# A change to a kernel

A Trainium2 kernel in raw Bass. Each change is traced through the code before it is run; then its result is given, and at the end why.

## The inputs

From the reference program:

~~~python
kernel_name = 'mk_cond_seq_d4_seqx_r8_67f8dc'
~~~

The reference program's inputs, by name, type and shape:

~~~text
x: float32 [32, 128, 128]
cond_1024: float32 [32, 128]
mask_BxSxSx11_ik0: int32 [32, 128, 128, 11]
L0_cond_W_mod: float32 [128, 768]
L0_cond_b_mod: float32 [768]
L0_cond_W_qkv: float32 [128, 3072]
L0_cond_W_out: float32 [1024, 128]
L0_cond_b_out: float32 [128]
L0_cond_W1: float32 [128, 512]
L0_cond_b1: float32 [512]
L0_cond_W2: float32 [512, 128]
L0_cond_b2: float32 [128]
L1_cond_norm1_w: float32 [128]
L1_cond_film1_w: float32 [128, 256]
L1_cond_film1_b: float32 [256]
L1_cond_q_w: float32 [128, 128]
L1_cond_q_b: float32 [128]
L1_cond_k_w: float32 [128, 128]
L1_cond_k_b: float32 [128]
L1_cond_v_w: float32 [128, 128]
L1_cond_v_b: float32 [128]
L1_cond_proj_w: float32 [128, 128]
L1_cond_proj_b: float32 [128]
L1_cond_norm2_w: float32 [128]
L1_cond_film2_w: float32 [128, 256]
L1_cond_film2_b: float32 [256]
L1_cond_mlp_w1: float32 [128, 512]
L1_cond_mlp_b1: float32 [512]
L1_cond_mlp_w2: float32 [512, 128]
L1_cond_mlp_b2: float32 [128]
L2_cond_W_ada: float32 [128, 768]
L2_cond_b_ada: float32 [768]
L2_cond_Wq: float32 [128, 128]
L2_cond_bq: float32 [128]
L2_cond_Wk: float32 [128, 128]
L2_cond_bk: float32 [128]
L2_cond_Wv: float32 [128, 128]
L2_cond_bv: float32 [128]
L2_cond_Wo: float32 [128, 128]
L2_cond_bo: float32 [128]
L2_cond_W1: float32 [128, 512]
L2_cond_b1: float32 [512]
L2_cond_W2: float32 [512, 128]
L2_cond_b2: float32 [128]
L3_cond_W_self: float32 [128, 256]
L3_cond_b_self: float32 [128]
L3_cond_w_bias: float32 [11]
L3_cond_b_bias: float32 []
L3_cond_Wq: float32 [2, 128, 128]
L3_cond_bq: float32 [2, 128]
L3_cond_Wk: float32 [2, 128, 128]
L3_cond_bk: float32 [2, 128]
L3_cond_Wout: float32 [2, 16, 8, 128]
L3_cond_bout: float32 [2, 128]
~~~

## The kernel

This version passes the check below. Parts that the changes do not touch are left out, as marked.

~~~python
from contextlib import ExitStack
import concourse.bass as bass
from concourse import mybir
F32 = mybir.dt.float32
I32 = mybir.dt.int32
ALU = mybir.AluOpType
ACT = mybir.ActivationFunctionType
AX = mybir.AxisListType
D = 128
B = 32
G = 4
NG = B // G
T = G * D
H0, DH0 = 16, 64
C0 = H0 * DH0 // D
H2, DH2 = 16, 8
FF = 4
NK3 = 20
# ... lines 19 to 31 left out
ROW = {}
_n = 0
for _name, _k in BIAS_ROWS:
    ROW[_name] = _n
    _n += _k
NROWS = _n
NMOD = 16
# ... lines 39 to 41 left out
UA = 2 * C0
UB = 1 + G * H2 // 4
NJ = 2 * G
# ... lines 45 to 67 stand in the diff
        return self.full_sems[self.at[use][0]]
    def free_sem(self, use):
        return self.free_sems[self.at[use][0]]
    def count(self, it, use):
        b, n = self.at[use]
        return it * self.per[b] + n
    def empty(self, it, use):
        return self.free_sem(use), self.count(it, use) + 1
    def full(self, it, use):
        return self.full_sem(use), self.count(it, use) + 1
    def drained(self, it, use):
        return self.free_sem(use), self.count(it, use) + 2
    def last_in_banks(self, uses):
        return {self.at[u][0]: u for u in uses}.values()
class Count:
    def __init__(self, nc, ctx, name, per):
        self.sem = ctx.enter_context(nc.semaphore(name))
        self.per = per
    def nth(self, it, n):
        return self.sem, it * self.per + n + 1
class Chain:
    def __init__(self, nc, ctx, name, per):
        self.sem = ctx.enter_context(nc.semaphore(name))
        self.per = per
# ... lines 92 to 99 left out
        for _ in range(follow):
            next(front)
            done += 1
    for _ in range(FRONT_STEPS - done):
# ... lines 104 to 107 left out
    for _ in stream:
        pass
def build(nc, t, out):
    front_uses = []
# ... lines 112 to 131 stand in the diff
        def sem(name):
            return ctx.enter_context(nc.semaphore(name))
        def count(name, per):
            return Count(nc, ctx, name, per)
        def flat(ap):
            return ap.rearrange("p a b -> p (a b)")
        def wide(ap, n):
            p, a = ap.shape
            return ap.unsqueeze(2).to_broadcast([p, a, n])
        def tok(b):
            return slice(b * D, (b + 1) * D)
        w_qkv = sb("w_qkv", [D, 3 * H0 * DH0])
        w_out = sb("w_out", [D, C0, D])
        w_up = sb("w_up", [D, 3, FF * D])
# ... lines 146 to 149 left out
        col = sb("col", [D, NROWS])
        condT = sb("condT", [D, 2, B])
        mod = sb("mod", [D, NMOD, B + G])
        bout3 = sb("bout3", [D, 1])
        ident = sb("ident", [D, D])
# ... lines 155 to 167 left out
        fq = sb("fq", [D, 2, T])
# ... lines 169 to 171 left out
        w_mod = fattnT[:, 0:4, :].rearrange("p c (k d) -> p (c k) d", d=D)
        w3_raw = fattnT[:, 4:6, :].rearrange("p c (k d) -> p (c k) d", d=D)
        bias_rows = fattnT[0:NROWS, 6, 0:D]
        cond_raw = fattnT[0:B, 6, D:2 * D]
        cond = fattnT[0:B, 6, 2 * D:4 * D].rearrange("p (a d) -> p a d", a=2)
# ... lines 177 to 180 left out
        frsum = sb("frsum", [D, UA, 4])
        frinv = sb("frinv", [D, UA, 4])
# ... lines 183 to 192 left out
        hT = sb("hT", [D, T])
        qk = sb("qk", [D, 2, T])
        oT = sb("oT", [D, T])
        yT = sb("yT", [D, T])
        hid = sb("hid", [D, FF, T])
        v1 = sb("v1", [D, G, D])
        prob_space = sb("prob_space", [D, 2 * NP, T])
        probs = prob_space[:, 0:NP, :].rearrange("p s (i k) -> p s i k", i=4)
        probsT = prob_space[:, NP:2 * NP, :].rearrange("p s (i k) -> p s i k", i=4)
# ... lines 202 to 205 left out
        km = km_space[:, 0:4, :]
# ... lines 207 to 217 left out
        k3 = sb("k3", [D, 2, G * NK3])
        vbd = sb("vbd", [HC * NK3, 3, G, 2, D])
        nmax3 = sb("nmax3", [D, NJ, H3])
        rsum3 = sb("rsum3", [D, NJ, H3])
        rinv3 = sb("rinv3", [D, NJ, H3])
        p3 = flat(prob_space[:, 0:5, :]).rearrange("p (j h m) -> p j h m", j=NJ, h=H3)
# ... lines 224 to 226 left out
        kbd = flat(km_space[:, :, :]).rearrange("p (d b h m) -> p d b h m", d=2, b=G, h=H3)
# ... lines 228 to 241 stand in the diff
        consts_ready = sem("consts_ready")
# ... lines 243 to 256 left out
        frinv_ready = count("frinv_ready", UA)
# ... lines 258 to 275 left out
        shifted3 = count("shifted3", NJ)
        exp3_ready = count("exp3_ready", NJ)
        rinv3_ready = count("rinv3_ready", NJ)
        normed3 = count("normed3", NJ)
# ... lines 280 to 359 left out
        def _(pool):
# ... lines 361 to 387 left out
            def front(g):
                for s in range(ATT_STEPS):
                    if 0 <= s - 3 < UA:
# ... lines 391 to 408 stand in the diff
                        pool.wait_ge(adj_loaded, (g + 1) * (16 * (1 + G)))
                    if p >= 2:
                        pool.wait_ge(*adj_summed.nth(g, p - 2))
                    pool.tensor_tensor(held[:, 1:2], half[:, 0:1], half[:, 1:2], ALU.mult)
                    src = (adj1 if d else adj0)[:, e0 * L3:(e0 + n) * L3].rearrange("p (e l) -> p e l", l=L3)
                    f = edge_views(p, adjf)
                    pool.tensor_copy(f, src).then_inc(adjf_ready.sem, 1)
                    pool.wait_ge(*adjf_ready.nth(g, p))
                    wl = wlab[0:f.shape[0], :].unsqueeze(1).to_broadcast([f.shape[0], n, L3])
                    pool.tensor_tensor(edge_views(p, adjw), f, wl, ALU.mult).then_inc(adjw_ready.sem, 1)
                def rsqrt(k):
                    pool.wait_ge(*var_ready.nth(g, k - 1))
                    pool.tensor_tensor(rstd[:, 1, :], veps[:, 1, :], half[:, :], ALU.pow).then_inc(rstd_ready.sem, 1)
                def norm(u):
# ... lines 423 to 485 stand in the diff
            run(pool, lambda: front_rsqrt(0), front, back)
        @block.scalar
        def _(act):
# ... lines 489 to 503 left out
            def front(g):
                for s in range(ATT_STEPS):
                    if s % 2 == 0 and s // 2 < C0:
# ... lines 507 to 509 left out
                        for r in range(2):
                            rows = slice(r * DH0, (r + 1) * DH0)
                            ins = act.activation(fk[rows, c % 2, r, :], ps[rows, :], ACT.Copy)
                        ins.then_inc(FM.free_sem(f"k_{c}"), 1)
                    if 0 <= s - 2 < UA:
                        u = s - 2
                        act.wait_ge(*fmax_ready.nth(g, u))
                        if u >= NP:
                            act.wait_ge(*FT.full(g, u - NP))
                        ps = FS.bank(u)
                        for i in range(4):
# ... lines 521 to 535 stand in the diff
                    ps = M.bank(use)
                    act.activation(dst, ps[:, :], ACT.Identity, bias=col[:, b:b + 1]).then_inc(M.free_sem(use), 1)
# ... lines 538 to 571 stand in the diff
                yield
                yield
# ... lines 574 to 581 stand in the diff
                        exps(s + 1)
                    if 2 <= s <= UB:
# ... lines 584 to 590 left out
                act.activation(x3T, ps[:, :], ACT.Copy).then_inc(M.free_sem("xt3"), 1)
                yield
                yield
# ... lines 594 to 609 stand in the diff
            run(act, lambda: None, front, back)
        @block.tensor
        def _(pe):
            pe.wait_ge(consts_ready, 1)
# ... lines 614 to 630 stand in the diff
            def turn(ring, g, use, src):
                pe.wait_ge(*ring.empty(g, use))
                ps = ring.bank(use)
# ... lines 634 to 636 left out
            def front_norm(g, ring, ring_g):
                pe.wait_ge(*fz_ready.nth(g, 0))
                turn(ring, ring_g, "ln0", fz)
            def front(g):
                def linear(use, w):
                    pe.wait_ge(*FM.empty(g, use))
                    ps = FM.bank(use)
                    pe.matmul(ps[:, :], w, fhT[:, :], start=True, stop=True).then_inc(FM.full_sem(use), 1)
                for s in range(ATT_STEPS):
# ... lines 646 to 656 left out
                    if 0 <= s - 2 < UA:
# ... lines 658 to 662 left out
                        pe.wait_ge(*FS.empty(g, u))
                        ps = FS.bank(u)
                        for i in range(2):
                            b = 2 * (u % 2) + i
# ... lines 667 to 682 stand in the diff
                        ps = FM.bank(f"a_{c}")
                        for b in range(G):
                            for r in range(2):
                                u = 2 * c + b // 2
# ... lines 687 to 706 stand in the diff
            def back(g):
                def linear(use, terms):
                    pe.wait_ge(*M.empty(g, use))
                    ps = M.bank(use)
                    for i, (w, a) in enumerate(terms):
                        ins = pe.matmul(ps[:, :], w, a, start=(i == 0), stop=(i == len(terms) - 1))
# ... lines 713 to 729 stand in the diff
                    pe.wait_ge(*M.drained(g, use))
                    turn(M, g, turned, yT)
# ... lines 732 to 741 stand in the diff
                def token_values(l, w):
                    pe.wait_ge(*M.empty(g, f"v{l}"))
# ... lines 744 to 749 left out
                linear("q1", [(w_l1[:, 0, :], hT[:, :])])
                linear("k1", [(w_l1[:, 1, :], hT[:, :])])
                token_values(1, w_l1[:, 2, :])
# ... lines 753 to 767 stand in the diff
                for b in range(G):
                    ins = pe.matmul(ps[:, tok(b)], v1[:, b, :], probsT[:, 0, b, :], start=True, stop=True)
                ins.then_inc(M.full_sem("a1"), 1)
                yield
                pe.wait_ge(*M.drained(g, "a1"))
                yield from output("o1", "y1", [(w_l1[:, 3, :], oT[:, :])])
                yield from mlp(1)
# ... lines 775 to 781 stand in the diff
                for s in range(L2_STEPS):
                    if s < UB - 1:
                        b, strip = s // 4, s % 4
# ... lines 785 to 799 stand in the diff
                            pe.wait_ge(*M.empty(g, "a2"))
                            ps = M.bank("a2")
                        ps = M.bank("a2")
# ... lines 803 to 807 left out
                            ins.then_inc(M.full_sem("a2"), 1)
# ... lines 809 to 819 left out
                ins.then_inc(M.full_sem("adj"), 1)
# ... lines 821 to 837 left out
                ins.then_inc(M.full_sem("k3"), 1)
                yield
                for s in range(L3_STEPS):
                    if s < 3:
# ... lines 842 to 844 left out
                        for i in range(G // 2):
# ... lines 846 to 851 left out
                            ins.then_inc(M.full_sem(f"vbd_{s}_{i}"), 1)
                    if s < NJ:
# ... lines 854 to 876 stand in the diff
                            pe.wait_ge(*M.empty(g, "a3"))
                            ps = M.bank("a3")
                        else:
                            ps = M.bank("a3")
                        for c, (h0, nh) in enumerate(CH3):
                            rows = nh * NK3
# ... lines 883 to 885 left out
                            ins.then_inc(M.full_sem("a3"), 1)
# ... lines 887 to 895 left out
            run(pe, prologue, front, back)
        @block.vector
        def _(dve):
# ... lines 899 to 913 stand in the diff
                m = SCALE[k]
                if RMS[k]:
                    w = ROW["L1_cond_norm1_w"] + (k - 2)
# ... lines 917 to 952 left out
            def gate(dst, ps, bias, g_):
# ... lines 954 to 967 stand in the diff
                ps = ring.bank("ln0")
                modulate(fhT, ps, fmod[:, 1, :], fmod[:, 0, :]).then_inc(ring.free_sem("ln0"), 1)
            def front(g):
                for s in range(ATT_STEPS):
                    if s // 2 < C0:
                        c = s // 2
# ... lines 974 to 1004 stand in the diff
                gate(fyT, ps, ROW["L0_cond_b_out"], fmod[:, 2, :]).then_inc(FM.free_sem("o0"), 1)
                yield
                dve.wait_ge(x_res_in, g * 16 + 16)
                dve.wait_ge(*FM.full(g, "y0"))
                ps = FM.bank("y0")
                dve.tensor_tensor(flat(x[:, :, :]), ps[:, :], flat(x_res[:, :, :]), ALU.add).then_inc(FM.free_sem("y0"), 1)
                yield
            def back(g):
# ... lines 1013 to 1018 stand in the diff
                    dve.wait_ge(*M.full(g, f"ln{k}"))
                    ps = M.bank(f"ln{k}")
                    modulate(hT, ps, gmod[:, SCALE[k], :], gmod[:, SHIFT[k], :]).then_inc(M.free_sem(f"ln{k}"), 1)
                    yield
# ... lines 1023 to 1030 left out
                def output(use, turned, bias):
# ... lines 1032 to 1038 left out
                    dve.wait_ge(*M.full(g, turned))
                    ps = M.bank(turned)
                    dve.tensor_tensor(flat(x[:, :, :]), ps[:, :], flat(x[:, :, :]), ALU.add).then_inc(M.free_sem(turned), 1)
# ... lines 1042 to 1059 stand in the diff
                    dve.wait_ge(*adjw_ready.nth(g, p))
# ... lines 1061 to 1072 stand in the diff
                dve.wait_ge(*dve_chain.last(g))
# ... lines 1074 to 1080 stand in the diff
                    dve.wait_ge(*M.full(g, "v1"))
                    ps = M.bank("v1")
# ... lines 1083 to 1099 stand in the diff
                yield
                dve.wait_ge(*M.drained(g, "v2"))
# ... lines 1102 to 1118 left out
                dve.tensor_copy(edge0[:, :, 1, :], ps[:, 0:2 * G * NK3].rearrange("p (a e) -> p a e", a=2)).then_inc(M.free_sem("adj"), 1)
# ... lines 1120 to 1131 left out
                ins.then_inc(M.free_sem("sum3"), 1)
# ... lines 1133 to 1147 left out
                ins.then_inc(M.free_sem("k3"), 1)
                yield
                for s in range(L3_STEPS):
                    if s < 3:
                        rows = CH3[s][1] * NK3
                        mask = blk3[0:rows, s, :, :].rearrange("p h g -> p (h g)").unsqueeze(1).to_broadcast([rows, G, D])
                        for i in range(G // 2):
                            dve.wait_ge(*M.full(g, f"vbd_{s}_{i}"))
                            ps = M.bank(f"vbd_{s}_{i}")
                            dst = vbd[0:rows, s, 2 * i:2 * i + 2, :, :].rearrange("p b d g -> p (b d) g")
# ... lines 1158 to 1168 stand in the diff
                    if 0 <= s - 3 < NJ:
                        j = s - 3
                        dve.wait_ge(*exp3_ready.nth(g, j))
                        dve.tensor_reduce(rsum3[:, j, :], p3[:, j, :, :], AX.X, ALU.add).then_inc(dve_chain.sem, 1)
# ... lines 1173 to 1177 left out
                dve.scalar_tensor_tensor(yT[:, :], ps[:, :], bout3[:, 0:1], sT[:, :], ALU.add, ALU.add).then_inc(M.free_sem("a3"), 1)
# ... lines 1179 to 1184 left out
                dve.tensor_tensor(flat(x_out[:, :, :]), ps[:, :], flat(x[:, :, :]), ALU.add).then_inc(M.free_sem("y3"), 1)
                dve.wait_ge(*M.drained(g, "y3"))
# ... lines 1187 to 1194 stand in the diff
    import concourse.bacc as bacc
    from concourse.bass_utils import run_bass_kernel_spmd
# ... lines 1197 to 1207 left out
~~~

## The check

Each version is built for the chip and then run in the instruction-level simulator with its race detector on. The run must end, and the outputs must be finite and agree with the reference within bounds. A version can fail by a data race, a semaphore race, a deadlock, NaN or inf, wrong values, a read of memory that it has not written, or a refusal by the build. The simulator fills memory that was never written with NaN and refuses most reads of bytes that still belong to an earlier tile.

## Change 1, to the kernel above

~~~diff
--- before.py
+++ after.py
@@ -45,23 +45,28 @@
 NP = 4
 DVE_LINKS = 24
 PIECES = [(0, 0, 40), (0, 40, 40), (1, 0, 32), (1, 32, 32), (1, 64, 32), (1, 96, 32)]
-ATT_STEPS = UA + 5
-FRONT_STEPS = ATT_STEPS + 3
+ATT_STEPS = UA + 4
+FRONT_STEPS = 2 * ATT_STEPS + 4
 L2_STEPS = G * H2 // 4 + 3
 L3_STEPS = NJ + 5
-MLP_PLAN = [2, 1, 0, 0, 1, 0]
+MLP_PLAN = [1, 1, 1, 0, 1, 0]
 PLAN = (MLP_PLAN
-        + [2, 1, 1, 1, 0, 1, 0, 0] + MLP_PLAN
-        + [2, 1, 0, 0] + [1 if i % 4 == 1 else 0 for i in range(L2_STEPS)] + [0, 0] + [1, 0, 0, 0, 0, 0]
-        + [0, 0, 0, 0] + [0] * L3_STEPS + [0, 0])
-assert sum(PLAN) <= FRONT_STEPS, (sum(PLAN), FRONT_STEPS)
+        + [1, 1, 1, 1, 1, 1, 1, 1, 0, 0] + MLP_PLAN
+        + [1, 1, 1, 1] + [1 if i % 3 == 1 else 0 for i in range(L2_STEPS)] + [1, 0] + MLP_PLAN
+        + [1, 1, 1, 1] + [1, 1, 0] * 4 + [0] + [0, 0])
+assert sum(PLAN) < FRONT_STEPS
+def in_turn(uses, banks):
+    return [(use, banks[i % len(banks)]) for i, use in enumerate(uses)]
 class Ring:
     def __init__(self, nc, ctx, name, banks, uses, ps=None):
         self.ps = ps or [ctx.enter_context(nc.psum_tensor(f"{name}{i}", [D, T], F32)) for i in range(banks)]
         self.full_sems = [ctx.enter_context(nc.semaphore(f"{name}{i}_full")) for i in range(banks)]
         self.free_sems = [ctx.enter_context(nc.semaphore(f"{name}{i}_free")) for i in range(banks)]
-        self.at = {u: (i % banks, i // banks) for i, u in enumerate(uses)}
-        self.per = [len(range(b, len(uses), banks)) for b in range(banks)]
+        self.at = {}
+        self.per = [0] * banks
+        for use, bank in uses:
+            self.at[use] = (bank, self.per[bank])
+            self.per[bank] += 1
     def bank(self, use):
         return self.ps[self.at[use][0]]
     def full_sem(self, use):
@@ -112,20 +117,20 @@
     for s in range(ATT_STEPS):
         if s // 2 < C0:
             front_uses += [f"q_{s // 2}", f"k_{s // 2}"] if s % 2 == 0 else [f"v_{s // 2}"]
-        if s >= 6 and s % 2 == 0 and (s - 6) // 2 < C0:
-            front_uses.append(f"a_{(s - 6) // 2}")
-        if s == UA + 3:
+        if s >= 5 and s % 2 == 1 and (s - 5) // 2 < C0:
+            front_uses.append(f"a_{(s - 5) // 2}")
+        if s == UA + 2:
             front_uses.append("ln0")
     front_uses += ["o0", "y0"]
-    back_uses = []
-    for l in range(3):
-        if l == 1:
-            back_uses += ["ln2", "q1", "k1", "v1", "a1", "o1", "y1"]
-        if l == 2:
-            back_uses += ["ln4", "k2", "q2", "v2", "a2", "o2", "y2"]
-        back_uses += [f"ln{2 * l + 1}"] + [f"f{l}_{c}" for c in range(FF)] + [f"g{l}", f"z{l}"]
-    back_uses += ["adj", "xt3", "sum3", "self3", "q3_0", "q3_1", "k3"]
-    back_uses += [f"vbd_{c}_{i}" for c in range(3) for i in range(G // 2)] + ["a3", "y3"]
+    def mlp_uses(l):
+        return [f"ln{2 * l + 1}"] + [f"f{l}_{c}" for c in range(FF)] + [f"g{l}", f"z{l}"]
+    back_uses = in_turn(mlp_uses(0) + ["ln2", "q1", "k1", "v1", ("A", 0), ("T", 0), "a1", "o1", "y1"]
+                        + mlp_uses(1) + ["ln4", "k2", "q2", "v2"], range(4))
+    back_uses += [("a2", 0)] + in_turn([("T", u) for u in range(1, UB)], [1]) + in_turn([("A", u) for u in range(1, UB)], [2, 3])
+    back_uses += in_turn(["o2", "y2"] + mlp_uses(2) + ["adj", "xt3", "sum3", "self3", "q3_0", "q3_1", "k3"], range(4))
+    back_uses += in_turn([f"vbd_{c}_{i}" for c in range(3) for i in range(G // 2)], [0, 1])
+    back_uses += [("a3", 0)] + in_turn([("S3", j) for j in range(NJ)], [2]) + in_turn([("T3", j) for j in range(NJ)], [3])
+    back_uses += [("y3", 1)]
     with ExitStack() as ctx:
         def sb(name, shape, dt=F32):
             return ctx.enter_context(nc.sbuf_tensor(name, shape, dt))
@@ -228,14 +233,11 @@
         q3 = qk
         kvrep = flat(hid[:, :, :])[:, 0:G * H3 * NK3].rearrange("p (b h m) -> p b h m", b=G, h=H3)
         p3T = flat(hid[0:HC * NK3, :, :])[:, G * H3 * NK3:].rearrange("p (s c q) -> p s c q", s=2, c=3)
-        FM = Ring(nc, ctx, "front_misc", 2, front_uses)
-        FS = Ring(nc, ctx, "front_scores", 1, range(UA))
-        FT = Ring(nc, ctx, "front_probsT", 1, range(UA))
-        M = Ring(nc, ctx, "misc", 2, back_uses)
-        jobs = [("A", u) for u in range(UB)] + [("J", j) for j in range(NJ)]
-        S = Ring(nc, ctx, "scores", 1, jobs)
-        PT = Ring(nc, ctx, "probsT_ps", 1, jobs)
-        FIRST = Ring(nc, ctx, "first_norm", 1, ["ln0"], ps=[M.ps[0]])
+        FM = Ring(nc, ctx, "front_misc", 2, in_turn(front_uses, [0, 1]))
+        FS = Ring(nc, ctx, "front_scores", 1, in_turn(range(UA), [0]))
+        FT = Ring(nc, ctx, "front_probsT", 1, in_turn(range(UA), [0]))
+        M = Ring(nc, ctx, "back", 4, back_uses)
+        FIRST = Ring(nc, ctx, "first_norm", 1, [("ln0", 0)], ps=[M.ps[0]])
         weights_in = sem("weights_in")
         early_in = sem("early_in")
         pool_setup = sem("pool_setup")
@@ -391,18 +393,16 @@
                         pool.wait_ge(*frinv_ready.nth(g, s - 3))
                         p = fprobs[:, (s - 3) % NP, :, :]
                         pool.tensor_tensor(p, p, wide(frinv[:, s - 3, :], D), ALU.mult).then_inc(fnormed.sem, 1)
-                    if s == UA + 1:
+                    yield
+                    if s == UA:
                         front_rsqrt(g + 1)
                     yield
-                yield
-                yield
-                yield
+                for _ in range(4):
+                    yield
             def back(g):
-                tick = [0]
-                def edges():
-                    p = tick[0] - 1
-                    tick[0] += 1
-                    if not 0 <= p < len(PIECES):
+                def edges(tick):
+                    p = (tick - 1) // 2
+                    if tick % 2 == 0 or p >= len(PIECES):
                         return
                     d, e0, n = PIECES[p]
                     if p == 0:
@@ -423,63 +423,70 @@
                     pool.wait_ge(*rinv_ready.nth(g, u))
                     p = probs[:, u % NP, :, :]
                     pool.tensor_tensor(p, p, wide(rinv[:, u, :], D), ALU.mult).then_inc(normed.sem, 1)
-                def mlp(l):
-                    rsqrt(2 * l + 1)
-                    for _ in range(6):
-                        edges()
-                        yield
-                yield from mlp(0)
-                rsqrt(2)
-                for i in range(8):
-                    edges()
-                    if i == 3:
-                        norm(0)
-                    yield
-                yield from mlp(1)
-                rsqrt(4)
-                yield
-                yield
-                pool.wait_ge(*M.drained(g, "k2"))
-                for b in range(G):
+                def head_keys(b):
                     kb = qk[:, 1, tok(b)].unsqueeze(1).to_broadcast([D, 4, D])
                     pool.tensor_tensor(km[:, :, tok(b)], kb, wide(head4[:, :], D), ALU.mult).then_inc(km_ready.sem, 1)
-                yield
-                yield
-                for s in range(L2_STEPS):
-                    if 1 <= s <= UB - 1:
-                        norm(s)
-                    yield
-                yield
-                yield
-                yield from mlp(2)
-                yield
-                yield
-                yield
                 def block_keys(b):
                     for d in range(2):
                         kk = k3[:, d, b * NK3:(b + 1) * NK3].unsqueeze(1).to_broadcast([D, H3, NK3])
                         ins = pool.tensor_tensor(kbd[:, d, b, :, :], kk, wide(head16[:, :], NK3), ALU.mult)
                     ins.then_inc(kbd_ready.sem, 1)
+                def mlp(l):
+                    rsqrt(2 * l + 1)
+                    for _ in range(6):
+                        yield
+                def first_part():
+                    yield from mlp(0)
+                    rsqrt(2)
+                    for step in range(10):
+                        if step == 5:
+                            norm(0)
+                        yield
+                    yield from mlp(1)
+                for tick, _ in enumerate(first_part()):
+                    edges(tick)
+                    yield
+                rsqrt(4)
+                yield
+                yield
+                yield
+                pool.wait_ge(*M.drained(g, "k2"))
+                head_keys(0)
+                yield
+                for s in range(L2_STEPS):
+                    if 1 <= s <= UB - 1:
+                        norm(s)
+                    if s % 4 == 1 and s // 4 + 1 < G:
+                        head_keys(s // 4 + 1)
+                    yield
+                yield
+                yield
+                yield from mlp(2)
+                yield
+                yield
+                yield
                 pool.wait_ge(*M.drained(g, "k3"))
                 block_keys(0)
                 yield
                 pool.wait_ge(*bias_ready.nth(g, 0))
                 for s in range(L3_STEPS):
                     if s < NJ:
-                        pool.wait_ge(*S.drained(g, ("J", s)))
+                        pool.wait_ge(*M.drained(g, ("S3", s)))
                         b, d = s // 2, s % 2
                         nb = nbias[:, d, b * NK3:(b + 1) * NK3].unsqueeze(1).to_broadcast([D, H3, NK3])
                         pool.tensor_tensor(p3[:, s, :, :], p3[:, s, :, :], nb, ALU.add).then_inc(biased3.sem, 1)
                     if 0 <= s - 1 < NJ:
                         j = s - 1
                         pool.wait_ge(*max3_ready.nth(g, j))
-                        pool.tensor_tensor(p3[:, j, :, :], p3[:, j, :, :], wide(nmax3[:, j, :], NK3), ALU.add).then_inc(shifted3.sem, 1)
+                        pool.tensor_tensor(p3[:, j, :, :], p3[:, j, :, :], wide(nmax3[:, j, :], NK3),
+                                           ALU.add).then_inc(shifted3.sem, 1)
                     if s % 2 == 0 and s // 2 + 1 < G:
                         block_keys(s // 2 + 1)
                     if 0 <= s - 3 < NJ:
                         j = s - 3
                         pool.wait_ge(*rinv3_ready.nth(g, j))
-                        pool.tensor_tensor(p3[:, j, :, :], p3[:, j, :, :], wide(rinv3[:, j, :], NK3), ALU.mult).then_inc(normed3.sem, 1)
+                        pool.tensor_tensor(p3[:, j, :, :], p3[:, j, :, :], wide(rinv3[:, j, :], NK3),
+                                           ALU.mult).then_inc(normed3.sem, 1)
                     yield
                 yield
                 yield
@@ -521,15 +528,15 @@
                             ins = act.activation(fprobs[:, u % NP, i, :], ps[:, tok(i)], ACT.Exp,
                                                  bias=fnegmax[:, u, i:i + 1], accum_out=frsum[:, u, i:i + 1])
                         ins.then_inc(FS.free_sem(u), 1)
-                    if 0 <= s - 4 < UA:
-                        u = s - 4
+                    yield
+                    if 0 <= s - 3 < UA:
+                        u = s - 3
                         act.wait_ge(*FT.full(g, u))
                         ps = FT.bank(u)
                         act.activation(flat(fprobsT[:, u % NP, :, :]), ps[:, :], ACT.Copy).then_inc(FT.free_sem(u), 1)
                     yield
-                yield
-                yield
-                yield
+                for _ in range(4):
+                    yield
             def back(g):
                 def biased(use, dst, b):
                     act.wait_ge(*M.full(g, use))
@@ -538,34 +545,37 @@
                 def exps(u):
                     act.wait_ge(*max_ready.nth(g, u))
                     if u >= NP:
-                        act.wait_ge(*PT.full(g, ("A", u - NP)))
-                    ps = S.bank(("A", u))
+                        act.wait_ge(*M.full(g, ("T", u - NP)))
+                    ps = M.bank(("A", u))
                     for i in range(4):
                         ins = act.activation(probs[:, u % NP, i, :], ps[:, tok(i)], ACT.Exp,
                                              bias=negmax[:, u, i:i + 1], accum_out=rsum[:, u, i:i + 1])
-                    ins.then_inc(S.free_sem(("A", u)), 1)
+                    ins.then_inc(M.free_sem(("A", u)), 1)
                 def probs_out(u):
-                    act.wait_ge(*PT.full(g, ("A", u)))
-                    ps = PT.bank(("A", u))
-                    act.activation(flat(probsT[:, u % NP, :, :]), ps[:, :], ACT.Copy).then_inc(PT.free_sem(("A", u)), 1)
+                    act.wait_ge(*M.full(g, ("T", u)))
+                    ps = M.bank(("T", u))
+                    act.activation(flat(probsT[:, u % NP, :, :]), ps[:, :], ACT.Copy).then_inc(M.free_sem(("T", u)), 1)
                 def mlp(l, b1):
                     yield
                     yield
-                    for i in range(2):
-                        for c in range(2 * i, 2 * i + 2):
-                            act.wait_ge(*M.full(g, f"f{l}_{c}"))
-                            ps = M.bank(f"f{l}_{c}")
-                            act.activation(hid[:, c, :], ps[:, :], ACT.Gelu, bias=col[:, b1 + c:b1 + c + 1]).then_inc(M.free_sem(f"f{l}_{c}"), 1)
-                        yield
+                    yield
+                    for c in range(FF):
+                        act.wait_ge(*M.full(g, f"f{l}_{c}"))
+                        ps = M.bank(f"f{l}_{c}")
+                        act.activation(hid[:, c, :], ps[:, :], ACT.Gelu,
+                                       bias=col[:, b1 + c:b1 + c + 1]).then_inc(M.free_sem(f"f{l}_{c}"), 1)
+                    yield
                     yield
                     yield
                 yield from mlp(0, ROW["L0_cond_b1"])
                 yield
                 yield
+                yield
                 biased("k1", qk[:, 1, :], ROW["L1_cond_k_b"])
                 yield
                 exps(0)
                 yield
+                yield
                 probs_out(0)
                 yield
                 yield
@@ -574,8 +584,8 @@
                 yield from mlp(1, ROW["L1_cond_mlp_b1"])
                 yield
                 yield
+                yield
                 biased("k2", qk[:, 1, :], ROW["L2_cond_bk"])
-                yield
                 yield
                 for s in range(L2_STEPS):
                     if s < UB - 1:
@@ -594,16 +604,17 @@
                 yield
                 yield
                 for s in range(L3_STEPS):
-                    if 0 <= s - 1 < NJ:
-                        act.wait_ge(*shifted3.nth(g, s - 1))
-                        act.activation(p3[:, s - 1, :, :], p3[:, s - 1, :, :], ACT.Exp).then_inc(exp3_ready.sem, 1)
+                    if 0 <= s - 2 < NJ:
+                        act.wait_ge(*shifted3.nth(g, s - 2))
+                        act.activation(p3[:, s - 2, :, :], p3[:, s - 2, :, :], ACT.Exp).then_inc(exp3_ready.sem, 1)
                     if 0 <= s - 4 < NJ:
                         j = s - 4
-                        act.wait_ge(*PT.full(g, ("J", j)))
-                        ps = PT.bank(("J", j))
+                        act.wait_ge(*M.full(g, ("T3", j)))
+                        ps = M.bank(("T3", j))
                         act.activation(p3T[:, j % 2, 0:2, :], ps[0:HC * NK3, 0:2 * D].rearrange("p (c q) -> p c q", c=2), ACT.Copy)
                         rows = CH3[2][1] * NK3
-                        act.activation(p3T[0:rows, j % 2, 2, :], ps[0:rows, 2 * D:3 * D], ACT.Copy).then_inc(PT.free_sem(("J", j)), 1)
+                        act.activation(p3T[0:rows, j % 2, 2, :], ps[0:rows, 2 * D:3 * D],
+                                       ACT.Copy).then_inc(M.free_sem(("T3", j)), 1)
                     yield
                 yield
                 yield
@@ -614,17 +625,17 @@
             pe.wait_ge(early_in, EARLY[0])
             for i in range(8):
                 pe.transpose(M.ps[i // 4][:, tok(i % 4)], w3_raw[:, i, :], ident[:, :])
-            pe.transpose(S.ps[0][:, 0:NROWS], bias_rows[:, :], ident[0:NROWS, 0:NROWS])
+            pe.transpose(M.ps[2][:, 0:NROWS], bias_rows[:, :], ident[0:NROWS, 0:NROWS])
             pe.wait_ge(silu_ready, 2)
             for i in range(2):
-                ins = pe.transpose(S.ps[0][:, D + i * B:D + (i + 1) * B], cond[:, i, :], ident[0:B, 0:B])
+                ins = pe.transpose(M.ps[2][:, D + i * B:D + (i + 1) * B], cond[:, i, :], ident[0:B, 0:B])
             ins.then_inc(pe_setup, 1)
             pe.wait_ge(dve_setup, 3)
             for m in range(NMOD):
-                ins = pe.matmul(PT.ps[0][:, m * B:(m + 1) * B], w_mod[:, m, :], condT[:, 0 if m < 6 else 1, :],
+                ins = pe.matmul(M.ps[3][:, m * B:(m + 1) * B], w_mod[:, m, :], condT[:, 0 if m < 6 else 1, :],
                                 start=True, stop=True)
             ins.then_inc(pe_setup, 1)
-            for ring in (FM, FS, FT, M, S, PT, FIRST):
+            for ring in (FM, FS, FT, M, FIRST):
                 for free in ring.free_sems:
                     pe.sem_inc(free, 1)
             pe.wait_ge(setup_done, 1)
@@ -667,16 +678,19 @@
                             ins = pe.matmul(ps[:, 2 * i * D:2 * (i + 1) * D], fq[:, c % 2, tok(b)], fk[:, c % 2, :, tok(b)],
                                             start=True, stop=True)
                         ins.then_inc(FS.full_sem(u), 1)
-                    if 0 <= s - 4 < UA:
-                        u = s - 4
+                    if s == UA + 2:
+                        front_norm(g + 1, FM, g)
+                    yield
+                    if 0 <= s - 3 < UA:
+                        u = s - 3
                         pe.wait_ge(*fnormed.nth(g, u))
                         pe.wait_ge(*FT.empty(g, u))
                         ps = FT.bank(u)
                         for i in range(4):
                             ins = pe.transpose(ps[:, tok(i)], fprobs[:, u % NP, i, :], ident[:, :])
                         ins.then_inc(FT.full_sem(u), 1)
-                    if s >= 6 and s % 2 == 0 and (s - 6) // 2 < C0:
-                        c = (s - 6) // 2
+                    if s >= 5 and s % 2 == 1 and (s - 5) // 2 < C0:
+                        c = (s - 5) // 2
                         pe.wait_ge(*FM.drained(g, f"v_{c}"))
                         pe.wait_ge(*FT.drained(g, 2 * c + 1))
                         pe.wait_ge(*FM.empty(g, f"a_{c}"))
@@ -687,20 +701,19 @@
                                 ins = pe.matmul(ps[r * DH0:(r + 1) * DH0, tok(b)], fv[:, c % 3, b, r * DH0:(r + 1) * DH0],
                                                 fprobsT[:, u % NP, 2 * (b % 2) + r, :], start=True, stop=True)
                         ins.then_inc(FM.full_sem(f"a_{c}"), 1)
-                    if s == UA + 3:
-                        front_norm(g + 1, FM, g)
                     yield
                 for i in range(2):
                     if i == 0:
                         pe.wait_ge(*FM.empty(g, "o0"))
-                        ps = FM.bank("o0")
                     else:
                         pe.wait_ge(*FM.drained(g, f"a_{C0 - 1}"))
+                    ps = FM.bank("o0")
                     for c in range(C0 // 2 * i, C0 // 2 * (i + 1)):
                         ins = pe.matmul(ps[:, :], w_out[:, c, :], fattnT[:, c, :], start=(c == 0), stop=(c == C0 - 1))
                     if i:
                         ins.then_inc(FM.full_sem("o0"), 1)
                     yield
+                yield
                 pe.wait_ge(*FM.drained(g, "o0"))
                 turn(FM, g, "y0", fyT)
                 yield
@@ -713,17 +726,18 @@
                     ins.then_inc(M.full_sem(use), 1)
                 def norm_turn(k):
                     yield
+                    yield
                     pe.wait_ge(*z_ready.nth(g, k - 1))
                     turn(M, g, f"ln{k}", z)
                     yield
                     pe.wait_ge(*M.drained(g, f"ln{k}"))
                 def probs_turn(u):
                     pe.wait_ge(*normed.nth(g, u))
-                    pe.wait_ge(*PT.empty(g, ("A", u)))
-                    ps = PT.bank(("A", u))
+                    pe.wait_ge(*M.empty(g, ("T", u)))
+                    ps = M.bank(("T", u))
                     for i in range(4):
                         ins = pe.transpose(ps[:, tok(i)], probs[:, u % NP, i, :], ident[:, :])
-                    ins.then_inc(PT.full_sem(("A", u)), 1)
+                    ins.then_inc(M.full_sem(("T", u)), 1)
                 def output(use, turned, terms):
                     linear(use, terms)
                     yield
@@ -732,10 +746,9 @@
                     yield
                 def mlp(l):
                     yield from norm_turn(2 * l + 1)
-                    for i in range(2):
-                        for c in range(2 * i, 2 * i + 2):
-                            linear(f"f{l}_{c}", [(w_up[:, l, tok(c)], hT[:, :])])
-                        yield
+                    for c in range(FF):
+                        linear(f"f{l}_{c}", [(w_up[:, l, tok(c)], hT[:, :])])
+                    yield
                     for use in M.last_in_banks([f"f{l}_{c}" for c in range(FF)]):
                         pe.wait_ge(*M.drained(g, use))
                     yield from output(f"g{l}", f"z{l}", [(w_down[:, l, c, :], hid[:, c, :]) for c in range(FF)])
@@ -753,15 +766,16 @@
                 yield
                 for use in M.last_in_banks(["q1", "k1"]):
                     pe.wait_ge(*M.drained(g, use))
-                pe.wait_ge(*S.empty(g, ("A", 0)))
-                ps = S.bank(("A", 0))
+                pe.wait_ge(*M.empty(g, ("A", 0)))
+                ps = M.bank(("A", 0))
                 for b in range(G):
                     ins = pe.matmul(ps[:, tok(b)], qk[:, 0, tok(b)], qk[:, 1, tok(b)], start=True, stop=True)
-                ins.then_inc(S.full_sem(("A", 0)), 1)
+                ins.then_inc(M.full_sem(("A", 0)), 1)
+                yield
                 yield
                 probs_turn(0)
                 yield
-                pe.wait_ge(*PT.drained(g, ("A", 0)))
+                pe.wait_ge(*M.drained(g, ("T", 0)))
                 pe.wait_ge(*M.drained(g, "v1"))
                 pe.wait_ge(*M.empty(g, "a1"))
                 ps = M.bank("a1")
@@ -775,7 +789,6 @@
                 yield from norm_turn(4)
                 linear("k2", [(w_l2[:, 1, :], hT[:, :])])
                 linear("q2", [(w_l2[:, 0, :], hT[:, :])])
-                yield
                 token_values(2, w_l2[:, 2, :])
                 yield
                 pe.wait_ge(*M.drained(g, "q2"))
@@ -785,15 +798,15 @@
                         rows = slice(32 * strip, 32 * strip + 32)
                         if strip == 0:
                             pe.wait_ge(*km_ready.nth(g, b))
-                        pe.wait_ge(*S.empty(g, ("A", s + 1)))
-                        ps = S.bank(("A", s + 1))
-                        pe.matmul(ps[:, :], qk[rows, 0, tok(b)], km[rows, :, tok(b)], start=True, stop=True).then_inc(S.full_sem(("A", s + 1)), 1)
+                        pe.wait_ge(*M.empty(g, ("A", s + 1)))
+                        ps = M.bank(("A", s + 1))
+                        pe.matmul(ps[:, :], qk[rows, 0, tok(b)], km[rows, :, tok(b)], start=True, stop=True).then_inc(M.full_sem(("A", s + 1)), 1)
                     if 2 <= s <= UB:
                         probs_turn(s - 1)
                     if 3 <= s <= UB + 1:
                         u = s - 2
                         b, strip = (u - 1) // 4, (u - 1) % 4
-                        pe.wait_ge(*PT.drained(g, ("A", u)))
+                        pe.wait_ge(*M.drained(g, ("T", u)))
                         if strip == 0:
                             pe.wait_ge(*vm_ready.nth(g, b))
                         if u == 1:
@@ -854,23 +867,23 @@
                         b, d = s // 2, s % 2
                         if d == 0:
                             pe.wait_ge(*kbd_ready.nth(g, b))
-                        pe.wait_ge(*S.empty(g, ("J", s)))
-                        ps = S.bank(("J", s))
+                        pe.wait_ge(*M.empty(g, ("S3", s)))
+                        ps = M.bank(("S3", s))
                         pe.matmul(ps[:, 0:H3 * NK3], q3[:, d, tok(b)],
-                                  kbd[:, d, b, :, :].rearrange("p h m -> p (h m)"), start=True, stop=True).then_inc(S.full_sem(("J", s)), 1)
+                                  kbd[:, d, b, :, :].rearrange("p h m -> p (h m)"), start=True, stop=True).then_inc(M.full_sem(("S3", s)), 1)
                     if 0 <= s - 4 < NJ:
                         j = s - 4
                         pe.wait_ge(*normed3.nth(g, j))
-                        pe.wait_ge(*PT.empty(g, ("J", j)))
-                        ps = PT.bank(("J", j))
+                        pe.wait_ge(*M.empty(g, ("T3", j)))
+                        ps = M.bank(("T3", j))
                         for c, (h0, nh) in enumerate(CH3):
                             ins = pe.transpose(ps[0:nh * NK3, tok(c)],
                                                p3[:, j, h0:h0 + nh, :].rearrange("p h m -> p (h m)"), ident[:, :])
-                        ins.then_inc(PT.full_sem(("J", j)), 1)
+                        ins.then_inc(M.full_sem(("T3", j)), 1)
                     if 0 <= s - 5 < NJ:
                         j = s - 5
                         b, d = j // 2, j % 2
-                        pe.wait_ge(*PT.drained(g, ("J", j)))
+                        pe.wait_ge(*M.drained(g, ("T3", j)))
                         if j == 0:
                             for use in M.last_in_banks([f"vbd_{c}_{i}" for c in range(3) for i in range(G // 2)]):
                                 pe.wait_ge(*M.drained(g, use))
@@ -899,15 +912,15 @@
             def setup_step(ins):
                 ins.then_inc(dve_setup, 1)
             dve.wait_ge(pe_setup, 1)
-            setup_step(dve.tensor_copy(condT[:, :, :], S.ps[0][:, D:D + 2 * B].rearrange("p (a b) -> p a b", a=2)))
-            setup_step(dve.tensor_copy(col[:, :], S.ps[0][:, 0:NROWS]))
+            setup_step(dve.tensor_copy(condT[:, :, :], M.ps[2][:, D:D + 2 * B].rearrange("p (a b) -> p a b", a=2)))
+            setup_step(dve.tensor_copy(col[:, :], M.ps[2][:, 0:NROWS]))
             for i in range(2):
                 ins = dve.tensor_copy(w3[:, 4 * i:4 * i + 4, :], M.ps[i][:, :].rearrange("p (a b) -> p a b", a=4))
             setup_step(ins)
             dve.wait_ge(pe_setup, 2)
             dve.wait_ge(dve_setup, 3)
             dve.memset(mod[:, :, B:B + G], 0.0)
-            setup_step(dve.tensor_tensor(mod[:, :, 0:B], PT.ps[0][:, :].rearrange("p (m b) -> p m b", m=NMOD),
+            setup_step(dve.tensor_tensor(mod[:, :, 0:B], M.ps[3][:, :].rearrange("p (m b) -> p m b", m=NMOD),
                                          wide(col[:, 0:NMOD], B), ALU.add))
             dve.wait_ge(dve_setup, 4)
             for k in range(6):
@@ -954,14 +967,15 @@
                 for b in range(G):
                     ins = dve.tensor_scalar(dst[:, tok(b)], ps[:, tok(b)], col[:, bias:bias + 1], g_[:, b:b + 1], ALU.add, ALU.mult)
                 return ins
-            def front_norm_a(g):
+            def front_statistics(g):
                 front_chain.n = 0
                 dve.wait_ge(x_norm_in, g * 16 + 16)
                 statistics(front_chain, g, 0, x_norm, 0).then_inc(fvar_ready.sem, 1)
                 assert front_chain.n == front_chain.per
+            def front_normalize(g):
                 dve.wait_ge(*frstd_ready.nth(g, 0))
                 normalize(0, fz, x_norm, 0).then_inc(fz_ready.sem, 1)
-            def front_norm_b(g, ring, ring_g):
+            def front_modulate(g, ring, ring_g):
                 dve.tensor_copy(fmod[:, 0:2, :], mod[:, 0:2, bass.ds(g * G, G)]).then_inc(fmod_ready.sem, 1)
                 dve.wait_ge(*fmod_ready.nth(g, 0))
                 dve.wait_ge(*ring.full(ring_g, "ln0"))
@@ -974,31 +988,36 @@
                         if s % 2 == 0:
                             dve.wait_ge(*FM.full(g, f"q_{c}"))
                             ps = FM.bank(f"q_{c}")
-                            dve.tensor_scalar(fq[:, c % 2, :], ps[:, :], DH0 ** -0.5, None, ALU.mult).then_inc(FM.free_sem(f"q_{c}"), 1)
+                            dve.tensor_scalar(fq[:, c % 2, :], ps[:, :], DH0 ** -0.5, None,
+                                              ALU.mult).then_inc(FM.free_sem(f"q_{c}"), 1)
                         else:
                             dve.wait_ge(*FM.full(g, f"v_{c}"))
                             ps = FM.bank(f"v_{c}")
                             dve.tensor_copy(flat(fv[:, c % 3, :, :]), ps[:, :]).then_inc(FM.free_sem(f"v_{c}"), 1)
+                    if 0 <= s - 3 < UA:
+                        dve.wait_ge(*FS.drained(g, s - 3))
+                        dve.reciprocal(frinv[:, s - 3, :], frsum[:, s - 3, :]).then_inc(frinv_ready.sem, 1)
                     if 0 <= s - 2 < UA:
                         dve.wait_ge(*FS.full(g, s - 2))
                         ps = FS.bank(s - 2)
                         dve.tensor_reduce(fnegmax[:, s - 2, :], ps[:, :].rearrange("p (h k) -> p h k", h=4),
                                           AX.X, ALU.max, negate=True).then_inc(fmax_ready.sem, 1)
-                    if 0 <= s - 3 < UA:
-                        dve.wait_ge(*FS.drained(g, s - 3))
-                        dve.reciprocal(frinv[:, s - 3, :], frsum[:, s - 3, :]).then_inc(frinv_ready.sem, 1)
-                    if s >= 6 and s % 2 == 0 and (s - 6) // 2 < C0:
-                        c = (s - 6) // 2
+                    if s == UA + 2:
+                        front_modulate(g + 1, FM, g)
+                    yield
+                    if s >= 5 and s % 2 == 1 and (s - 5) // 2 < C0:
+                        c = (s - 5) // 2
                         dve.wait_ge(*FM.full(g, f"a_{c}"))
                         ps = FM.bank(f"a_{c}")
                         dve.tensor_copy(fattnT[:, c, :], ps[:, :]).then_inc(FM.free_sem(f"a_{c}"), 1)
+                    if s == UA:
+                        front_statistics(g + 1)
                     if s == UA + 1:
-                        front_norm_a(g + 1)
-                    if s == UA + 3:
-                        front_norm_b(g + 1, FM, g)
+                        front_normalize(g + 1)
                     yield
                 yield
                 dve.tensor_copy(fmod[:, 2, :], mod[:, GATE["o0"], bass.ds(g * G, G)]).then_inc(fgate_ready.sem, 1)
+                yield
                 dve.wait_ge(*fgate_ready.nth(g, 0))
                 dve.wait_ge(*FM.full(g, "o0"))
                 ps = FM.bank("o0")
@@ -1013,6 +1032,7 @@
                 dve_chain.n = 0
                 def norm(k):
                     statistics(dve_chain, g, 1, x, k).then_inc(var_ready.sem, 1)
+                    yield
                     dve.wait_ge(*rstd_ready.nth(g, k - 1))
                     normalize(1, z, x, k).then_inc(z_ready.sem, 1)
                     yield
@@ -1042,18 +1062,16 @@
                     dve.wait_ge(*M.drained(g, turned))
                     yield
                 def row_max(u):
-                    dve.wait_ge(*S.full(g, ("A", u)))
-                    ps = S.bank(("A", u))
+                    dve.wait_ge(*M.full(g, ("A", u)))
+                    ps = M.bank(("A", u))
                     dve.tensor_reduce(negmax[:, u, :], ps[:, :].rearrange("p (h k) -> p h k", h=4), AX.X,
                                       ALU.max, negate=True).then_inc(max_ready.sem, 1)
                 def inverse(u):
-                    dve.wait_ge(*S.drained(g, ("A", u)))
+                    dve.wait_ge(*M.drained(g, ("A", u)))
                     dve.reciprocal(rinv[:, u, :], rsum[:, u, :]).then_inc(rinv_ready.sem, 1)
-                tick = [0]
-                def edges():
-                    p = tick[0] - 2
-                    tick[0] += 1
-                    if not 0 <= p < len(PIECES):
+                def edges(tick):
+                    p = (tick - 3) // 2
+                    if tick % 2 == 0 or not 0 <= p < len(PIECES):
                         return
                     d, e0, n = PIECES[p]
                     dst = edge1[:, :, e0:e0 + n] if d else edge0[:, :, 0, e0:e0 + n]
@@ -1061,12 +1079,11 @@
                     dve.tensor_reduce(dst[:, 0, :], edge_views(p, adjf), AX.X, ALU.add)
                     dve.tensor_reduce(dst[:, 1, :], edge_views(p, adjw), AX.X, ALU.add).then_inc(adj_summed.sem, 1)
                 def with_edges(steps):
-                    for _ in steps:
-                        edges()
+                    for tick, _ in enumerate(steps):
+                        edges(tick)
                         yield
                 def mlp(l, b2):
                     yield from norm(2 * l + 1)
-                    yield
                     yield
                     yield from output(f"g{l}", f"z{l}", b2)
                 dve.tensor_copy(gmod[:, :, :], mod[:, :, bass.ds(g * G, G)]).then_inc(dve_chain.sem, 1)
@@ -1074,7 +1091,6 @@
                 dve.tensor_copy(gcond[:, :], condT[:, 1, bass.ds(g * G, G)]).then_inc(dve_chain.sem, 1)
                 dve.wait_ge(*dve_chain.last(g))
                 dve.wait_ge(*FM.drained(g, "y0"))
-                yield from with_edges(mlp(0, ROW["L0_cond_b2"]))
                 def layer1():
                     yield from norm(2)
                     scaled_q("q1", qk[:, 0, :], ROW["L1_cond_q_b"], D ** -0.5)
@@ -1083,17 +1099,20 @@
                     dve.tensor_copy(flat(v1[:, :, :]), ps[:, :]).then_inc(M.free_sem("v1"), 1)
                     yield
                     row_max(0)
+                    yield
                     inverse(0)
                     yield
                     yield
                     biased("a1", oT[:, :], ROW["L1_cond_v_b"])
                     yield
                     yield from output("o1", "y1", ROW["L1_cond_proj_b"])
-                yield from with_edges(layer1())
-                yield from mlp(1, ROW["L1_cond_mlp_b2"])
+                def first_part():
+                    yield from mlp(0, ROW["L0_cond_b2"])
+                    yield from layer1()
+                    yield from mlp(1, ROW["L1_cond_mlp_b2"])
+                yield from with_edges(first_part())
                 yield from norm(4)
                 scaled_q("q2", qk[:, 0, :], ROW["L2_cond_bq"], DH2 ** -0.5)
-                yield
                 dve.wait_ge(*M.full(g, "v2"))
                 ps = M.bank("v2")
                 dve.tensor_copy(flat(v1[:, :, :]), ps[:, :]).then_inc(M.free_sem("v2"), 1)
@@ -1158,11 +1177,11 @@
                             dve.tensor_tensor(dst, ps[0:rows, :].rearrange("p (a g) -> p a g", a=4), mask, ALU.mult).then_inc(M.free_sem(f"vbd_{s}_{i}"), 1)
                     if s < NJ:
                         b, d = s // 2, s % 2
-                        dve.wait_ge(*S.full(g, ("J", s)))
-                        ps = S.bank(("J", s))
+                        dve.wait_ge(*M.full(g, ("S3", s)))
+                        ps = M.bank(("S3", s))
                         kp = keep[:, d, b * NK3:(b + 1) * NK3].unsqueeze(1).to_broadcast([D, H3, NK3])
                         dve.tensor_tensor(p3[:, s, :, :], ps[:, 0:H3 * NK3].rearrange("p (h m) -> p h m", h=H3), kp,
-                                          ALU.mult).then_inc(S.free_sem(("J", s)), 1)
+                                          ALU.mult).then_inc(M.free_sem(("S3", s)), 1)
                     if 0 <= s - 1 < NJ:
                         dve.wait_ge(*biased3.nth(g, s - 1))
                         dve.tensor_reduce(nmax3[:, s - 1, :], p3[:, s - 1, :, :], AX.X, ALU.max, negate=True).then_inc(max3_ready.sem, 1)
@@ -1187,8 +1206,9 @@
                 yield
                 assert dve_chain.n == DVE_LINKS, dve_chain.n
             def prologue():
-                front_norm_a(0)
-                front_norm_b(0, FIRST, 0)
+                front_statistics(0)
+                front_normalize(0)
+                front_modulate(0, FIRST, 0)
             run(dve, prologue, front, back)
 def kernel(**inputs):
     import numpy as np
~~~

### Trace

1. Hunks in order.
 - Constants: `ATT_STEPS` 21→20, `FRONT_STEPS` 24→44, new `PLAN`; `Ring` takes (use, bank) pairs.
 - Use lists: `a_c` moves to odd s≥5, `ln0` to s=18; back uses are spread over 4 banks.
 - Rings: S and PT are removed; M has 4 banks named "back".
 - Pool: two front yields per s, `edges(tick)`, `head_keys(b)` one at a time.
 - ACT: FT copy at s-3 in the second half, one gelu tick, layer-3 exp at s-2.
 - PE: setup in `M.ps[2]`/`M.ps[3]`, ring renames, FT at s-3, `a_c`, `o0`.
 - DVE: norms are split at a yield, front norm becomes three functions, edges run on odd ticks.

2. PSUM and semaphores. FM 2 + FS 1 + FT 1 + M 4 = 8 banks, each [128,512] fp32 = 2 KiB. Before: 2+1+1+2+1+1 = 8. Ring semaphores: S and PT gave up 4 and M gained 4. The Trainium skill states 8 banks per partition, so this fits.

3. Schedule totals. C0=8, UA=16, UB=17, NJ=8, L2_STEPS=19, L3_STEPS=13. PLAN length is 6+10+6+4+19+2+6+4+13+2 = 72. Its sum is 4+8+4+4+6+1+4+4+8 = 43 < 44. Front yields: Pool and ACT 40+4; PE 40+2+1+1; DVE 40+4. All are 44. The one step left over is index 43, with the DVE add into `x`. Does it hit `x` while back still reads it? The loop `for _ in range(FRONT_STEPS - done)` follows the plan. The back's last `x` read, for `x_out`, lies within the 72 ticks. The old plan also left one step (23 of 24), so the place is kept.

4. Front, steady state. PE writes FS(u) at s=u+2, first half; DVE max and ACT exp are in the same half. DVE reciprocal and Pool normalization come at s=u+3 first half, PE FT(u) and the ACT copy at s=u+3 second half. `a_c` at s=2c+5 second half needs FT.drained(2c+1), made at s=2c+4. No wait points forward. `fprobsT` slot u%4: the copy of u waits for FT(u), issued at u+3; the read of u-4 was issued at s=u+1 (even u) or s=u (odd). Closed. `fv` slot c%3: `v_{c+3}` is at s=2c+7, the read at 2c+5. Closed.

5. FM banks. s0: q0→0, k0→1; s1: v0→0; s2: q1→1, k1→0; s5: v2→0, a0→1; s6: q3→0, k3→1; s15: v7→0, a5→1; s17: a6→0; s18: ln0→1; s19: a7→0; o0→1; y0→0. PE issues in that order (v before a in one s, ln0 alone at 18). Does `o0` part one read unfinished `fattnT[:,0..3]`? a0–a3 all sit in bank 1, and `FM.empty(g, "o0")` counts past them. Part two waits `a_7` in bank 0, which covers a6; a4 and a5 are in bank 1 and covered already. Closed.

6. Next group's norm. DVE `front_statistics` at s=16 second half, Pool `front_rsqrt` in the same half, DVE normalize at s=17 second half, PE `front_norm` and DVE `front_modulate` at s=18 first half. `fhT` is overwritten after `FM.full(ln0)`, behind the last v matmul at s=15. The Trainium skill says matmuls complete in program order. The tail is PE o0 at steps 40 and 41, DVE gate at 42, PE y0 and DVE add at 43. No cycle.

7. Back MLP ticks. 0: DVE statistics, Pool rsqrt. 1: normalize. 2: PE ln, DVE modulate. 3: PE f×4, ACT gelu×4. 4: g. 5: z. DVE's removed yield pays for the one inside `norm`; each engine has 6. f0_0..f0_3 take banks 1,2,3,0, and `last_in_banks` waits for all four.

8. Layer 1, 10 ticks. 3: q1(0), k1(1), v1(2). 4: A0(3), max, exps. 5: inverse, Pool norm. 6: T0(0), copy. 7: a1(1). 8: o1(2). 9: y1(3). T0 follows q1, a1 follows k1 and y1 follows A0, each behind `empty`. ACT has four yields after `probs_out`, giving 10 as well.

9. Edges. Pool runs piece p at tick 2p+1 (1,3..11), DVE at 2p+3 (3..13). Pool's wait for piece p-2 is met at DVE tick 2p-1. At DVE tick 1, p=-1 returns. All six lie inside the 22 ticks of `first_part`. Closed.

10. Layer 2. k2(0), q2(1), v2(2) at tick 3; then a2→0, T→1, A1→2, A2→3, and so on. A(u) waits for A(u-2), T(u) for T(u-1), copied by ACT at s=u while PE writes T(u) at s=u+1. Is `km` late? `head_keys(1)` runs at s=1, needed at s=4; then 5 for 8, 9 for 12. At s=13, b=4 is refused by `< G`. Keys in `qk[:,1]` stay until q3, long after. a2 alone holds bank 0, so no other `start=True` clears its bits. The last A15/A16 precede ln5(2) and f2_0(3) behind `empty`.

11. Layer 3. S3(j) at tick j in bank 2; bias j, max and shift j+1; exp j+2; sum, inverse and normalization j+3; T3 in bank 3 and its copy j+4; a3 in bank 0 at j+5. In tick s, DVE's max(s-1) needs Pool's bias from s-1, and Pool's shift(s-1) follows that max; ACT's exp(s-2) needs the shift from the prior tick. No cycle. `p3T` slot j%2 is rewritten after T3(j), issued after a3(j-2). Does S3 read q3 before it is drained? vbd_0_1 in bank 1 waits for q3_0, and S3(0) in bank 2 waits for q3_1, both ahead of the matmul. `block_keys(s//2+1)` at even s is two steps early.

12. Implied waits. Two banks made, for example, `sum3` wait for `adj` and `self3` for `xt3` through `empty`; now they wait for g2 and z2. If PE relied on that to read `x3T`, a race would appear. The lines from "adj" to "k3" are left out on PE, so this stays open. Printed code elsewhere waits with explicit `drained` (ln, q1/k1, v1, a1, y, T). `vbd_0_0` formerly shared a bank with q3_1, not k3, so a wait for k3 there could never have come from the bank alone.

13. Setup. `M.ps[2]` takes the bias and cond transposes, `M.ps[3]` 16×32 = 512 columns, exactly one bank. DVE reads both under `pe_setup` 1 and 2. FIRST shares `M.ps[0]`; M's first use ln1 needs `z_ready`, produced by DVE after its FIRST read. Closed.

14. Split norms. A back statistic may now have front work between it and normalize. The printed calls use index 0 for front and 1 for back (`rstd[:, 1, :]`, `veps[:, 1, :]`), so the printed scratch does not collide.

15. Forecast: no printed line fails. The riskiest new access is PE's use of banks whose reuse no longer implies earlier drains; for S3 reading q3 it is closed by `pe.wait_ge(*M.empty(g, ("S3", s)))` together with vbd_0_1's bank. The remaining doubt is a race in the unprinted adj–k3 section. A pass is expected.

Verdict before the run: it passes the check (chance of passing: 75 in 100).

### Result

The version passed the check.

## Why change 1 passed

A near version failed with a data race:

~~~text
RaceCondition: Single-core race (core 0)
READ(x) without proper synchronization with prior op WRITE(x) which is DVE instruction #421, but this READ is only synchronized with DVE instructions through #420.
Prior Instruction I-4913 : DVE TensorTensor wait:S[front_misc0_full]>=R[DVE_tmp_4910] out=[dt.float32@x_set:[[512, 128], [1, 512]]] in=[dt.float32@front_misc0_set:[[512, 128], [1, 512]], dt.float32@x_res_set:[[512, 128], [1, 512]]] op=AluOpType.add  update:S[front_misc0_free]++1
[cut]
~~~

From that version to this one:

~~~diff
--- before.py
+++ after.py
@@ -54,6 +54,6 @@
         + [1, 1, 1, 1, 1, 1, 1, 1, 0, 0] + MLP_PLAN
         + [1, 1, 1, 1] + [1 if i % 3 == 1 else 0 for i in range(L2_STEPS)] + [1, 0] + MLP_PLAN
-        + [1, 1, 1, 1] + [1, 1, 0] * 4 + [0] + [1, 0])
-assert sum(PLAN) <= FRONT_STEPS, (sum(PLAN), FRONT_STEPS)
+        + [1, 1, 1, 1] + [1, 1, 0] * 4 + [0] + [0, 0])
+assert sum(PLAN) < FRONT_STEPS
 def in_turn(uses, banks):
     return [(use, banks[i % len(banks)]) for i, use in enumerate(uses)]
~~~

The easiest break is `x`. The last front step, index 43, adds `y0` and `x_res` into `x` for the next group, while `back` of the current group still reads `x` for `x_out`. `x` is one buffer, and the printed `FM.drained(g, "y0")` wait stands only at the start of `back`, so that wait does not order that add against an earlier group's `x_out`. Placement behind the printed `M.drained(g, "y3")` wait, which follows the `x_out` add, does: the new `PLAN` sums to 4+8+4+4+6+1+4+4+8 = 43 over 72 entries, below `FRONT_STEPS` = 2*20+4 = 44. The add is therefore left to `for _ in range(FRONT_STEPS - done)`, and `assert sum(PLAN) < FRONT_STEPS` holds it there.

The near version ended its plan with `[1, 0]`: sum 44, which `<=` allowed. The add then fell at entry 70, one before the last. Its message names that add, the DVE TensorTensor reading `front_misc0` and `x_res` and writing `x`, as the unsynchronized prior write. The read is likely the `x_out` add in the last tick; the message does not name it. That order would likely also give `x_out` the wrong group's `x` (values not run). The rule comes from the code and the message: the overwrite of `x` must follow the last read of the old group. The original plan left the same step over, 23 of 24.

On a chip. No chip run of this version is shown, and a pass in the simulator leaves that open.

The trace in hindsight. The forecast was right. Step 3 decided it: it counted 43 of 44, placed the add into `x` at index 43 and asked whether `back` still reads `x`. Its close rests partly on left-out lines of `run` and of the layer-3 tail. The pass settles, for the simulator, the doubt left open in step 12 about the `adj` to `k3` waits. Steps 8, 10 and 14 also lean on lines left out. Step 15 named bank reuse as the riskiest access; the near run shows the `x` overwrite was the tighter place.

To carry over. When a software-pipelining plan is respread, count its sum against the other stream's yields and check that the step overwriting a single-buffered tensor still falls after the current group's last read, since a wait at the start of the next group does not cover it.
